# A change to a kernel

A Trainium2 kernel in raw Bass. Each change is traced through the code before it is run; then its result is given, and at the end why.

## The reference

~~~python
import numpy as np
import jax
import jax.numpy as jnp
def _softmax(x, axis=-1):
    return jax.nn.softmax(x, axis=axis)
def _gelu(x):
    return jax.nn.gelu(x, approximate=True)
def _silu(x):
    return jax.nn.silu(x)
def _sigmoid(x):
    return jax.nn.sigmoid(x)
def _layernorm(x, axis=-1, eps=1e-5):
    m = jnp.mean(x, axis=axis, keepdims=True)
    v = jnp.var(x, axis=axis, keepdims=True)
    return (x - m) / jnp.sqrt(v + eps)
def _scatter_add(tgt, idx, src, axis=0):
    return tgt.at[idx].add(src)
def _segment_sum(src, seg, n):
    return jax.ops.segment_sum(src, seg, n)
kernel_name = 'mk_adj_preln_d1_adj_256_0c8b20'
def setup_inputs(seed: int = 0):
    np.random.seed(seed)
    _w = jnp.asarray
    def _rec_inputs():
        import jax
        import jax.numpy as jnp
        _gk = jax.random.key(seed)
        x = -0.0002928 + 1 * jax.random.normal(jax.random.fold_in(_gk, 1), (8192, 256), jnp.float32)
        _a = jax.random.bernoulli(jax.random.fold_in(_gk, 2), 0.00195312, (8192, 8192))
        adj = _a.astype(jnp.int32)
        return x, adj
    x, adj = _rec_inputs()
    def _L0_gnn_setup():
        import jax, jax.numpy as jnp
        import numpy as np
        N = 16384
        F_IN = 256
        F_OUT = 256
        key = jax.random.key(seed)
        k1, k2, k3 = jax.random.split(key, 3)
        x = jax.random.normal(k1, (N, F_IN), dtype=jnp.float32)
        adj = jax.random.randint(k2, (N, N), 0, 2, dtype=jnp.int32)
        stdv = np.sqrt(6.0 / (2 * F_IN + F_OUT)).astype(np.float32)
        weight = jax.random.uniform(k3, (2 * F_IN, F_OUT), dtype=jnp.float32, minval=-stdv, maxval=stdv)
        bias = jnp.zeros((F_OUT,), dtype=jnp.float32)
        return {'x': x, 'adj': adj, 'weight': weight, 'bias': bias}
    _L0_gnn_all = _L0_gnn_setup()
    _L0_gnn_in = {k: v for k, v in _L0_gnn_all.items() if k in ('weight', 'bias', )}
    del _L0_gnn_all
    return {
        "x": x,
        "adj": adj,
        "L0_gnn_weight": _L0_gnn_in["weight"],
        "L0_gnn_bias": _L0_gnn_in["bias"],
    }
def reference(x, adj, L0_gnn_weight, L0_gnn_bias):
    import jax
    import jax.numpy as jnp
    def _L0_gnn_ref(x, adj, weight, bias):
        import jax, jax.numpy as jnp
        import numpy as np
        N = 16384
        F_IN = 256
        F_OUT = 256
        a = adj.astype(x.dtype)
        deg = jnp.sum(a, axis=1, keepdims=True)
        x1 = a @ x / deg
        n_x = jnp.concatenate([x1, x], axis=1)
        return n_x @ weight + bias
    h = jnp.maximum(_layernorm(x, axis=-1), 0.0)
    x = x + _L0_gnn_ref(h, adj, L0_gnn_weight, L0_gnn_bias)
    return x
_drawn_inputs = setup_inputs
def setup_inputs(seed=0):
    import zlib
    import numpy as np
    out = dict(_drawn_inputs(seed))
    spreads = {'L0_gnn_bias': (0.0, 0.1)}
    factors = {}
    for name, (base, spread) in spreads.items():
        noise = np.random.default_rng([zlib.crc32(name.encode()), seed]).standard_normal(out[name].shape)
        drawn = base * np.exp(spread * noise) if base else spread * noise
        out[name] = jnp.asarray(drawn.astype(out[name].dtype))
    for name, factor in factors.items():
        out[name] = (out[name] * factor).astype(out[name].dtype)
    return out
~~~

## The kernel

This version passes the check below. Lines that stand in the diff are not repeated here, as marked.

~~~python
import concourse.bass as bass
from concourse import mybir
from contextlib import ExitStack
def graph_layer_kernel(nc: bass.Bass, x: bass.AP, adj: bass.AP, weight: bass.AP, bias: bass.AP, out: bass.AP):
    fp32, fp16, bf16 = mybir.dt.float32, mybir.dt.float16, mybir.dt.bfloat16
    i32, u32 = mybir.dt.int32, mybir.dt.uint32
    ALU = mybir.AluOpType
    ACT = mybir.ActivationFunctionType
    P = 128
    N, F = x.shape
    FO = weight.shape[1]
    Q = 4
    K = P // Q
    NT = N // P
    PAIRS = NT // 2
    C = N // Q
# ... lines 17 to 32 stand in the diff
            return ctx.enter_context(nc.sbuf_tensor(name, shape, dt))
        def ps(name, shape, dt):
# ... lines 35 to 57 stand in the diff
        wrec = sb("wrec", [P, 1], fp32)
        wscale = sb("wscale", [P, 1], fp32)
        unscale = sb("unscale", [P, 1], fp32)
        ident = sb("ident", [P, P], fp16)
        fold = sb("fold", [P, P], bf16)
        gmask = sb("gmask", [P, 3, Q], fp32)
        rowsum = sb("rowsum", [P, 2, Q], fp32)
        rest = sb("rest", [P, 2, Q], fp32)
        sumparts = sb("sumparts", [P, 2, 3, Q], bf16)
        zero = sb("zero", [P, Q], fp32)
        degq = sb("degq", [P, 3 * Q], fp32)
        deg = sb("deg", [P, 1], fp32)
        rdeg = sb("rdeg", [P, 2], fp32)
        stats = sb("stats", [P, 2, XB, 6], fp32)
        mv = sb("mv", [P, NB, XB, 2], fp32)
        var = sb("var", [P, NB, XB], fp32)
        mneg = sb("mneg", [P, NB, XB], fp32)
        std = sb("std", [P, NB, XB], fp32)
        r0 = sb("r0", [P, NB, XB], fp32)
# ... lines 77 to 90 stand in the diff
        stats_v = sem("stats_v")
        std_ready = sem("std_ready")
        recip_ready = sem("recip_ready")
# ... lines 94 to 104 stand in the diff
        deg_done = sem("deg_done")
        deg_read = sem("deg_read")
        deg_sum = sem("deg_sum")
        rdeg_ready = sem("rdeg_ready")
# ... lines 109 to 125 stand in the diff
                eng.wait_ge(s, v)
        def load_adj(eng, t, e, h, quadrants):
            for q in quadrants:
                eng.dma_start(stage[K * q:K * q + K, e, h, :, :],
                              adj_v[t, e, q, :, 2 * h:2 * h + 2, :]).then_inc(staged[e][h], 16)
        block = ctx.enter_context(nc.Block())
# ... lines 132 to 142 stand in the diff
                    load_adj(sp, t, e, h, quadrants)
            def load_xt(t):
                after(sp, fin_done, t * 2)
# ... lines 146 to 172 stand in the diff
                for g in range(Q):
                    sp.dma_start(out_v[PAIRS - 1, g, :, e, :], res[K * g:K * g + K, e, :]).then_inc(last_sent, 16)
            sp.wait_ge(last_sent, 2 * 16 * Q)
        @block.gpsimd
        def _(pool):
            made = [0]
            def step(ins):
                made[0] += 1
                ins.then_inc(cstep, 1)
                pool.wait_ge(cstep, made[0])
            step(pool.memset(ident[:, :], 0.0))
            step(pool.memset(fold[:, :], 0.0))
            step(pool.memset(gmask[:, :, :], 0.0))
            step(pool.memset(zero[:, :], 0.0))
            for m, d in [(ident, 0)] + [(fold, d) for d in range(1 - Q, Q)]:
                step(pool.affine_select(out=m[:, :], in_=m[:, :], compare_op=ALU.not_equal, fill=1.0,
                                        base=-K * d, pattern=[[-1, P]], channel_multiplier=1))
            for g in range(Q):
                last = pool.memset(gmask[K * g:K * g + K, :, g], 1.0)
            last.then_inc(consts, 1)
            def norm_scale(b):
                pool.wait_ge(recip_ready, b + 1)
                step(pool.tensor_tensor(r1[:, b], r0[:, b], r0[:, b], ALU.mult))
                step(pool.tensor_tensor(r1[:, b], r1[:, b], var[:, b], ALU.mult))
# ... lines 197 to 207 stand in the diff
                n = t * 8 + 4 * e
                rows, left, parts = rowsum[:, e], rest[:, e], sumparts[:, e]
                pool.tensor_tensor(parts[:, 0], rows, zero[:, :], ALU.add).then_inc(split_step, 1)
                pool.wait_ge(split_step, n + 1)
                pool.tensor_tensor(left, rows, parts[:, 0], ALU.subtract).then_inc(split_step, 1)
                pool.wait_ge(split_step, n + 2)
                pool.tensor_tensor(parts[:, 1], left, zero[:, :], ALU.add).then_inc(split_step, 1)
                pool.wait_ge(split_step, n + 3)
# ... lines 216 to 238 stand in the diff
            def send(t):
# ... lines 240 to 253 stand in the diff
        def _(act):
# ... lines 255 to 267 stand in the diff
                after(act, group_done, t * 8 + (4 * e + g - 1))
                if g == 0:
                    after(act, sums_split, t * 2 + (e - 1))
                nc.scalar.activation(cast[:, g % 2], stage[:, e, g // 2, g % 2], ACT.Copy,
                                     accum_out=rowsum[:, e, g:g + 1]).then_inc(cast_done, 1)
# ... lines 273 to 285 stand in the diff
            def tile(t, e, loading=True):
                cast_group(t, e, 0)
                cast_group(t, e, 1)
                scale_low(t - 1, e)
                if loading:
# ... lines 291 to 309 stand in the diff
                tile(t, 0)
                tile(t, 1)
            tile(PAIRS - 1, 0, loading=False)
# ... lines 313 to 319 stand in the diff
            def step(ins):
# ... lines 321 to 342 stand in the diff
                    after(dve, agg_done, t * 2 + (e - 1))
                nc.vector.transpose(adjT[:, e, :, g, :], cast32[:, g % 2].rearrange("p (t k) -> p t k", k=K))\
                  .then_inc(group_done, 1)
            def degree(t, e):
                dve.wait_ge(deg_done, t * 2 + (e + 1))
                nc.vector.tensor_tensor(degq[:, :], p_deg[:, 0:3 * Q], gmask[:, :, :].rearrange("p a g -> p (a g)"),
                                        ALU.mult).then_inc(deg_read, 1)
                dve.wait_ge(deg_read, t * 2 + (e + 1))
# ... lines 351 to 430 stand in the diff
            def degree(t, e):
                pe.wait_ge(sums_split, t * 2 + (e + 1))
# ... lines 433 to 507 stand in the diff
    import numpy as _np
    import concourse.bacc as _bacc
    from concourse import mybir as _mybir
    from concourse.bass_utils import run_bass_kernel_spmd as _run
    nc = _bacc.Bacc("TRN2", target_bir_lowering=False, num_devices=1)
    arrays, args = {}, []
    for name in _INS:
        a = _np.ascontiguousarray(inputs[name])
        arrays[f"in_{name}_dram"] = a
        args.append(nc.dram_tensor(f"in_{name}_dram", a.shape, _mybir.dt.from_np(a.dtype), kind="ExternalInput").ap())
    for i, (shape, dtype) in enumerate(_OUTS):
        dt = _mybir.dt.from_np(_np.dtype(dtype))
        args.append(nc.dram_tensor(f"out_{i}_dram", shape, dt, kind="ExternalOutput").ap())
    graph_layer_kernel(nc, *args)
    r = _run(nc, [arrays], core_ids=[0])
    return r.results[0]["out_0_dram"]
~~~

## The check

Each version is built for the chip and then run in the instruction-level simulator with its race detector on. The run must end, and the outputs must be finite and agree with the reference within bounds. A version can fail by a data race, a semaphore race, a deadlock, NaN or inf, wrong values, a read of memory that it has not written, or a refusal by the build. The simulator fills memory that was never written with NaN and refuses most reads of bytes that still belong to an earlier tile.

## Change 1, to the kernel above

~~~diff
--- before.py
+++ after.py
@@ -17,16 +17,20 @@
     FC = F // P
     SCALE = 2.0 ** 11
     EPS = 1e-5
-    XB = 8
+    XB = 4
     NB = NT // XB
-    NX = 3
-    ORDER = [('x', 3), ('adj', 0), ('x', 4), ('adj', 1), ('x', 5), ('x', 6), ('adj', 2), ('x', 7), ('adj', 3)]
-    WITH = [[], [0, 1], [], [2, 3], [], [4, 5], [6, 7], []]
-    assert Q == 4 and F == 256 and FO == 256 and F * SCALE ** 2 < 65504 ** 2 and len(WITH) == NB
+    STATS, NORM, RELU, HIGH, LOW, TRANS, EVAC, AGG = 7, 5, 4, 3, 2, 1, -1, -8
+    STEPS = range(-STATS, PAIRS - EVAC)
+    CAST_AT = {0: 0, 2: 1, 4: 2, 6: 3, 22: 4, 24: 5, 29: 6, 31: 7}
+    DEG_AT = 10
+    ORDER = [('x', b) for b in range(1, 6)] + [('adj', 0), ('x', 6), ('x', 7), ('adj', 1)] + \
+            [('x', b) for b in range(8, NB)]
+    assert Q == 4 and F == 256 and FO == 256 and F * SCALE ** 2 < 65504 ** 2 and NB == 16
     adj_v = adj.rearrange("(g t k e) (q c) -> t e q k g c", g=Q, k=K, e=2, q=Q)
-    xt_v = x.rearrange("(g t k e) f -> t g k e f", g=Q, k=K, e=2)
+    xt_v = out.rearrange("(g t k e) f -> t g k e f", g=Q, k=K, e=2)
     out_v = out.rearrange("(g t k e) f -> t g k e f", g=Q, k=K, e=2)
     xb_v = x.rearrange("(g b t k e) f -> b g k t (e f)", g=Q, b=NB, k=K, e=2)
+    z_v = out.rearrange("(g b t k e) f -> b g k t (e f)", g=Q, b=NB, k=K, e=2)
     ctx = ExitStack()
     with ctx:
         def sb(name, shape, dt):
@@ -35,23 +39,24 @@
             return ctx.enter_context(nc.psum_tensor(name, shape, dt))
         def sem(name):
             return ctx.enter_context(nc.semaphore(name))
-        hparts = sb("hparts", [P, NT, 2 * F], fp16)
+        gparts = sb("gparts", [P, NT, 2 * F], fp16)
         stage = sb("stage", [P, 2, 2, 2, C], i32)
         cast = sb("cast", [P, 2, C], fp16)
         adjT = sb("adjT", [P, 2, PAIRS, Q, K], u32)
-        work = sb("work", [P, NX * XB * F], fp32)
-        xwork = work[:, :].rearrange("p (n t f) -> p n t f", n=NX, t=XB)
-        xadj = adjT[:, 1].rearrange("p t g k -> p (t g k)").bitcast(fp32).rearrange("p (n t f) -> p n t f", n=2, t=XB)
-        xb = [xwork[:, b] for b in range(NX)] + [xadj[:, 0], xadj[:, 1]] + [xwork[:, b] for b in range(NX)]
+        xlast = sb("xlast", [P, 4 * XB * F], fp32)
+        work = sb("work", [P, 8 * F], fp32)
+        regions = [adjT[:, 1].rearrange("p t g k -> p (t g k)").bitcast(fp32)] + \
+                  [stage[:, 1, h].rearrange("p g c -> p (g c)").bitcast(fp32) for h in range(2)] + [xlast[:, :]]
+        xb = [r.rearrange("p (n t f) -> p n t f", n=4, t=XB)[:, i] for r in regions for i in range(4)]
+        wsb = xlast[:, 3 * XB * F:].rearrange("p (c s f) -> p c s f", c=FC, s=2)
+        hf = work[:, :].rearrange("p (n t f) -> p n t f", n=4, t=2)
         xt = work[:, 0:2 * F].rearrange("p (n f) -> p n f", n=2)
         res = work[:, 2 * F:4 * F].rearrange("p (n f) -> p n f", n=2)
-        aggp = work[:, 4 * F:6 * F].bitcast(fp16).rearrange("p (n a f) -> p n a f", n=2, a=2)
-        tsb = work[:, 6 * F:10 * F].bitcast(fp16).rearrange("p (n c a m) -> p n c a m", n=2, c=2 * FC, a=2)
-        low = work[:, 10 * F:11 * F]
-        aggf = work[:, 11 * F:12 * F]
-        wsb = sb("wsb", [P, 2 * FC, FO], fp32)
+        low = work[:, 4 * F:5 * F]
+        aggf = work[:, 5 * F:6 * F]
+        hT = sb("hT", [P, 2, 2, FC, 2, P], fp16)
+        wparts = sb("wparts", [P, 2, FC, 2 * FO], fp16)
         biasb = sb("biasb", [P, 2, FO], fp32)
-        wparts = sb("wparts", [P, 2 * FC, 2, FO], fp16)
         wmax = sb("wmax", [P, 1], fp32)
         wtop = sb("wtop", [P, 1], fp32)
         wpow = sb("wpow", [P, 1], fp32)
@@ -77,14 +82,16 @@
         r1 = sb("r1", [P, NB, XB], fp32)
         rs = sb("rs", [P, NB, XB], fp32)
         nb = sb("nb", [P, NB, XB], fp32)
-        p_agg = [ps(f"p_agg{i}", [P, 2 * F], fp32) for i in range(2)]
-        p_t = [ps(f"p_t{i}", [P, 2 * FC, 2, P], fp16) for i in range(2)]
-        p_out = [ps(f"p_out{i}", [P, 512], fp32) for i in range(2)]
+        p_agg0 = ps("p_agg0", [P, 2 * F], fp32)
         p_deg = ps("p_deg", [P, 512], fp32)
+        p_t = [ps(f"p_t{i}", [P, 2, FC, 2, P], fp16) for i in range(2)]
+        p_gz = [ps(f"p_gz{i}", [P, 2, 2 * FO], fp32) for i in range(2)]
+        p_agg = [p_agg0, p_gz[0][:, 0]]
         adj16 = adjT[:, :, :, :, :].bitcast(fp16).rearrange("p s t g (k e) -> p s t (g k) e", e=2)
         cast32 = cast[:, :, :].bitcast(u32)
         x_in = [sem(f"x_in{b}") for b in range(NB)]
         w_in = sem("w_in")
+        bias_in = sem("bias_in")
         staged = [[sem(f"staged{e}{h}") for h in range(2)] for e in range(2)]
         consts = sem("consts")
         cstep = sem("cstep")
@@ -94,11 +101,20 @@
         wmax_ready = sem("wmax_ready")
         wtop_ready = sem("wtop_ready")
         wscale_ready = sem("wscale_ready")
+        w_scaled = sem("w_scaled")
+        w_high = sem("w_high")
         w_ready = sem("w_ready")
         norm_ready = sem("norm_ready")
         relu_done = sem("relu_done")
         high_done = sem("high_done")
         h_ready = sem("h_ready")
+        hT_done = sem("hT_done")
+        hT_ready = sem("hT_ready")
+        gz_done = sem("gz_done")
+        g_high = sem("g_high")
+        z_done = sem("z_done")
+        g_ready = sem("g_ready")
+        z_sent = [sem(f"z_sent{r}") for r in range(4)]
         cast_done = sem("cast_done")
         group_done = sem("group_done")
         sums_split = sem("sums_split")
@@ -109,17 +125,13 @@
         agg_done = sem("agg_done")
         low_ready = sem("low_ready")
         agg_sum = sem("agg_sum")
-        agg_high = sem("agg_high")
-        agg_ready = sem("agg_ready")
-        t_done = sem("t_done")
-        t_ready = sem("t_ready")
-        out_done = sem("out_done")
         fin_done = sem("fin_done")
         xt_in = sem("xt_in")
         xt_ready = sem("xt_ready")
         sent = sem("sent")
         last_sent = sem("last_sent")
         split_step = sem("split_step")
+        wstep = sem("wstep")
         vstep = sem("vstep")
         def after(eng, s, v):
             if not isinstance(v, int) or v > 0:
@@ -132,11 +144,16 @@
         @block.sync
         def _(sp):
             def load_x(b):
-                if b >= NX + 2:
-                    sp.wait_ge(h_ready, b - NX - 1)
+                if b == NB - 1:
+                    sp.wait_ge(w_ready, 1)
                 for g in (0, 2, 1, 3):
                     sp.dma_start(xb[b][K * g:K * g + K].rearrange("p (t e) f -> p t (e f)", e=2),
                                  xb_v[b, g]).then_inc(x_in[b], 16)
+            def store_z(b):
+                sp.wait_ge(z_done, 2 * b + 2)
+                for g in (0, 2, 1, 3):
+                    sp.dma_start(z_v[b, g], xb[b][K * g:K * g + K].rearrange("p (t e) f -> p t (e f)", e=2))\
+                      .then_inc(z_sent[b // 4], 16)
             def load_tile(t, e, quadrants=(0, 1)):
                 for h in range(2):
                     sp.wait_ge(cast_done, t * 8 + (4 * e + 2 * h + 2 - 8))
@@ -146,27 +163,31 @@
                 for g in range(Q):
                     sp.dma_start(xt[K * g:K * g + K], xt_v[t, g]).then_inc(xt_in, 16)
             load_x(0)
-            load_x(1)
-            load_x(2)
+            for s in range(2):
+                sp.dma_start(wsb[:, :, s, :], weight.rearrange("(s c p) f -> s p c f", s=2, p=P)[s]).then_inc(w_in, 16)
             for kind, i in ORDER:
                 if kind == "x":
                     load_x(i)
                 else:
-                    load_adj(sp, 0, i // 2, i % 2, (0, 2, 1, 3))
-            sp.dma_start(wsb[:, :, :], weight.rearrange("(c p) f -> p c f", p=P)).then_inc(w_in, 16)
+                    load_adj(sp, 0, 0, i, (0, 2, 1, 3))
             for e in range(2):
-                sp.dma_start(biasb[:, e], bias.rearrange("(a f) -> a f", a=1).broadcast_to([P, FO])).then_inc(w_in, 16)
+                sp.dma_start(biasb[:, e], bias.rearrange("(a f) -> a f", a=1).broadcast_to([P, FO]))\
+                  .then_inc(bias_in, 16)
+            for b in range(NB):
+                store_z(b)
+                if b in (8, 12):
+                    h = (b - 8) // 4
+                    sp.wait_ge(z_sent[h + 1], 4 * 16 * Q)
+                    load_adj(sp, 0, 1, h, (0, 2, 1, 3))
             load_tile(1, 0, (0, 2, 1, 3))
+            for r in range(4):
+                sp.wait_ge(z_sent[r], 4 * 16 * Q)
+            load_xt(0)
             load_tile(1, 1, (0, 2, 1, 3))
-            sp.wait_ge(h_ready, NB)
-            load_xt(0)
-            load_tile(2, 0)
-            load_tile(2, 1)
-            with sp.Fori(3, PAIRS) as t:
+            with sp.Fori(2, PAIRS) as t:
                 load_tile(t, 0)
-                load_xt(t - 2)
                 load_tile(t, 1)
-            load_xt(PAIRS - 2)
+                load_xt(t - 1)
             load_xt(PAIRS - 1)
             for e in range(2):
                 sp.wait_ge(fin_done, NT - 1 + e)
@@ -197,11 +218,10 @@
                 step(pool.tensor_scalar(r1[:, b], r1[:, b], -0.5 * SCALE, 1.5 * SCALE, ALU.mult, ALU.add))
                 step(pool.tensor_tensor(rs[:, b], r1[:, b], r0[:, b], ALU.mult))
                 pool.tensor_tensor(nb[:, b], mneg[:, b], rs[:, b], ALU.mult).then_inc(norm_ready, 1)
-            def low_part(b):
-                pool.wait_ge(high_done, b + 1)
-                hp = hparts[:, XB * b:XB * b + XB, :]
-                pool.tensor_tensor(hp[:, :, F:2 * F], xb[b], hp[:, :, 0:F],
-                                   ALU.subtract).then_inc(h_ready, 1)
+            def low_part(q):
+                pool.wait_ge(high_done, q + 1)
+                gp = gparts[:, 2 * q:2 * q + 2]
+                pool.tensor_tensor(gp[:, :, F:2 * F], hf[:, q % 4], gp[:, :, 0:F], ALU.subtract).then_inc(h_ready, 1)
             def split_sums(t, e):
                 pool.wait_ge(cast_done, t * 8 + (4 * e + 4))
                 after(pool, deg_done, t * 2 + (e - 1))
@@ -216,23 +236,17 @@
                 pool.tensor_tensor(left, left, parts[:, 1], ALU.subtract).then_inc(split_step, 1)
                 pool.wait_ge(split_step, n + 4)
                 pool.tensor_tensor(parts[:, 2], left, zero[:, :], ALU.add).then_inc(sums_split, 1)
-            norm_scale(0)
-            for b in range(NB):
-                if b + 1 < NB:
-                    norm_scale(b + 1)
-                low_part(b)
-                if b == 4:
+            for p in STEPS:
+                if p == 1 - STATS:
+                    pool.wait_ge(wmax_ready, 1)
+                    pool.partition_all_reduce(wtop[:, :], wmax[:, :], P, bass.bass_isa.ReduceOp.max)\
+                        .then_inc(wtop_ready, 1)
+                if (p + NORM) % 2 == 0 and 0 <= p + NORM < PAIRS:
+                    norm_scale((p + NORM) // 2)
+                if 0 <= p + LOW < PAIRS:
+                    low_part(p + LOW)
+                if p == DEG_AT:
                     split_sums(0, 0)
-                if b == NB - 1:
-                    split_sums(0, 1)
-            pool.wait_ge(wmax_ready, 1)
-            pool.partition_all_reduce(wtop[:, :], wmax[:, :], P, bass.bass_isa.ReduceOp.max).then_inc(wtop_ready, 1)
-            split_sums(1, 0)
-            pool.wait_ge(wscale_ready, 1)
-            step(pool.tensor_scalar(wsb[:, :, :], wsb[:, :, :], wscale[:, 0:1], None, ALU.mult))
-            step(pool.tensor_copy(wparts[:, :, 0, :], wsb[:, :, :]))
-            pool.tensor_tensor(wparts[:, :, 1, :], wsb[:, :, :], wparts[:, :, 0, :],
-                               ALU.subtract).then_inc(w_ready, 1)
             def add_bias(t):
                 pool.wait_ge(xt_in, t * (16 * Q) + 16 * Q)
                 pool.tensor_tensor(xt[:, :, :], xt[:, :, :], biasb[:, :, :], ALU.add).then_inc(xt_ready, 1)
@@ -240,14 +254,17 @@
                 pool.wait_ge(fin_done, t * 2 + 2)
                 for g in range(Q):
                     pool.dma_start(out_v[t, g], res[K * g:K * g + K]).then_inc(sent, 16)
+            split_sums(0, 1)
+            pool.wait_ge(bias_in, 32)
             add_bias(0)
+            split_sums(1, 0)
             split_sums(1, 1)
+            send(0)
             with pool.Fori(2, PAIRS) as t:
+                add_bias(t - 1)
                 split_sums(t, 0)
-                send(t - 2)
-                add_bias(t - 1)
                 split_sums(t, 1)
-            send(PAIRS - 2)
+                send(t - 1)
             add_bias(PAIRS - 1)
             pool.wait_ge(sent, 16 * Q * (PAIRS - 1))
         @block.scalar
@@ -255,13 +272,23 @@
             def sqrt_var(b):
                 act.wait_ge(stats_v, b + 1)
                 nc.scalar.activation(std[:, b], var[:, b], ACT.Sqrt).then_inc(std_ready, 1)
-            def relu(b, part=range(XB)):
+            def relu(q):
+                b = q // 2
                 act.wait_ge(norm_ready, b + 1)
-                for i in part:
-                    last = nc.scalar.activation(xb[b][:, i], xb[b][:, i], ACT.Relu,
+                after(act, h_ready, q - 3)
+                for e in range(2):
+                    i = 2 * (q % 2) + e
+                    last = nc.scalar.activation(hf[:, q % 4, e], xb[b][:, i], ACT.Relu,
                                                 bias=nb[:, b, i:i + 1], scale=rs[:, b, i:i + 1])
-                if part[-1] == XB - 1:
-                    last.then_inc(relu_done, 1)
+                last.then_inc(relu_done, 1)
+            def copy_hT(q):
+                act.wait_ge(hT_done, q + 1)
+                after(act, gz_done, q - 1)
+                nc.scalar.activation(hT[:, q % 2], p_t[q % 2][:, :, :, :, :], ACT.Copy).then_inc(hT_ready, 1)
+            def high_g(q):
+                act.wait_ge(z_done, q + 1)
+                nc.scalar.activation(gparts[:, 2 * q:2 * q + 2, 0:F], p_gz[q % 2][:, :, 0:F], ACT.Copy,
+                                     scale=1.0 / (SCALE * F)).then_inc(g_high, 1)
             def cast_group(t, e, g):
                 if g % 2 == 0:
                     act.wait_ge(staged[e][g // 2], t * (16 * Q) + 16 * Q)
@@ -273,13 +300,9 @@
             def scale_low(t, e):
                 act.wait_ge(agg_done, t * 2 + (e + 1))
                 act.wait_ge(rdeg_ready, t * 2 + (e + 1))
-                after(act, agg_ready, t * 2 + e)
+                after(act, agg_sum, t * 2 + e)
                 nc.scalar.activation(low, p_agg[e][:, F:2 * F], ACT.Copy,
                                      scale=rdeg[:, e:e + 1]).then_inc(low_ready, 1)
-            def copy_t(t, e):
-                act.wait_ge(t_done, t * 2 + (e + 1))
-                after(act, out_done, t * 2 + (e - 1))
-                nc.scalar.activation(tsb[:, e], p_t[e][:, :, :, :], ACT.Copy).then_inc(t_ready, 1)
             def load_half(t, e, h):
                 act.wait_ge(cast_done, t * 8 + (4 * e + 2 * h + 2 - 8))
                 load_adj(act, t, e, h, (2, 3))
@@ -291,19 +314,22 @@
                     load_half(t + 1, e, 0)
                 cast_group(t, e, 2)
                 cast_group(t, e, 3)
-                copy_t(t - 1, e)
                 if loading:
                     load_half(t + 1, e, 1)
-            sqrt_var(0)
-            relu(0, range(XB // 2))
-            sqrt_var(1)
-            relu(0, range(XB // 2, XB))
-            for b in range(1, NB):
-                if b + 1 < NB:
-                    sqrt_var(b + 1)
-                relu(b)
-                for i in WITH[b]:
-                    cast_group(0, i // Q, i % Q)
+            for p in STEPS:
+                if (p + NORM) % 2 == 0 and 0 <= p + NORM < PAIRS:
+                    sqrt_var((p + NORM) // 2)
+                if p == -NORM + 1:
+                    act.wait_ge(wscale_ready, 1)
+                    nc.scalar.activation(wsb, wsb, ACT.Copy, scale=wscale[:, 0:1]).then_inc(w_scaled, 1)
+                if 0 <= p + TRANS < PAIRS:
+                    copy_hT(p + TRANS)
+                if 0 <= p + EVAC < PAIRS:
+                    high_g(p + EVAC)
+                if 0 <= p + RELU < PAIRS:
+                    relu(p + RELU)
+                if p in CAST_AT:
+                    cast_group(0, CAST_AT[p] // Q, CAST_AT[p] % Q)
             tile(1, 0)
             tile(1, 1)
             with act.Fori(2, PAIRS - 1) as t:
@@ -313,7 +339,6 @@
             tile(PAIRS - 1, 1, loading=False)
             for e in range(2):
                 scale_low(PAIRS - 1, e)
-                copy_t(PAIRS - 1, e)
         @block.vector
         def _(dve):
             steps = [0]
@@ -321,22 +346,36 @@
                 steps[0] += 1
                 ins.then_inc(vstep, 1)
                 dve.wait_ge(vstep, steps[0])
-            def norm_stats(b):
-                dve.wait_ge(x_in[b], 16 * Q)
-                for i in range(XB):
+            def norm_stats(q):
+                b = q // 2
+                if q % 2 == 0:
+                    dve.wait_ge(x_in[b], 16 * Q)
+                for i in range(2 * (q % 2), 2 * (q % 2) + 2):
                     last = nc.vector.bn_stats(stats[:, b % 2, i], xb[b][:, i])
                 step(last)
-                for i in range(XB):
-                    last = nc.vector.bn_aggr(mv[:, b, i], stats[:, b % 2, i])
-                step(last)
-                nc.vector.tensor_scalar(var[:, b], mv[:, b, :, 1], EPS, None, ALU.add).then_inc(stats_v, 1)
-                step(nc.vector.tensor_scalar(mneg[:, b], mv[:, b, :, 0], -1.0, None, ALU.mult))
+                if q % 2 == 1:
+                    for i in range(XB):
+                        last = nc.vector.bn_aggr(mv[:, b, i], stats[:, b % 2, i])
+                    step(last)
+                    nc.vector.tensor_scalar(var[:, b], mv[:, b, :, 1], EPS, None, ALU.add).then_inc(stats_v, 1)
+                    step(nc.vector.tensor_scalar(mneg[:, b], mv[:, b, :, 0], -1.0, None, ALU.mult))
             def recip_std(b):
                 dve.wait_ge(std_ready, b + 1)
                 nc.vector.reciprocal(r0[:, b], std[:, b]).then_inc(recip_ready, 1)
-            def high_part(b):
-                dve.wait_ge(relu_done, b + 1)
-                nc.vector.tensor_copy(hparts[:, XB * b:XB * b + XB, 0:F], xb[b]).then_inc(high_done, 1)
+            def high_part(q):
+                dve.wait_ge(relu_done, q + 1)
+                nc.vector.tensor_copy(gparts[:, 2 * q:2 * q + 2, 0:F], hf[:, q % 4]).then_inc(high_done, 1)
+            def make_z(q):
+                dve.wait_ge(gz_done, q + 1)
+                z = xb[q // 2][:, 2 * (q % 2):2 * (q % 2) + 2]
+                nc.vector.scalar_tensor_tensor(out=z, in0=p_gz[q % 2][:, :, FO:2 * FO], scalar=unscale[:, 0:1],
+                                               in1=z, op0=ALU.mult, op1=ALU.add).then_inc(z_done, 1)
+            def low_g(q):
+                dve.wait_ge(g_high, q + 1)
+                gp = gparts[:, 2 * q:2 * q + 2]
+                nc.vector.scalar_tensor_tensor(out=gp[:, :, F:2 * F], in0=p_gz[q % 2][:, :, 0:F],
+                                               scalar=1.0 / (SCALE * F), in1=gp[:, :, 0:F],
+                                               op0=ALU.mult, op1=ALU.subtract).then_inc(g_ready, 1)
             def transpose_group(t, e, g):
                 dve.wait_ge(cast_done, t * 8 + (4 * e + g + 1))
                 if g == 0:
@@ -351,80 +390,81 @@
                 nc.vector.reduce_sum(deg[:, :], degq[:, :], axis=mybir.AxisListType.X).then_inc(deg_sum, 1)
                 dve.wait_ge(deg_sum, t * 2 + (e + 1))
                 nc.vector.reciprocal(rdeg[:, e:e + 1], deg[:, :]).then_inc(rdeg_ready, 1)
-            def scale_high(t, e):
+            def finish(t, e):
                 n = t * 2 + (e + 1)
                 dve.wait_ge(low_ready, n)
                 nc.vector.scalar_tensor_tensor(out=aggf, in0=p_agg[e][:, 0:F], scalar=rdeg[:, e:e + 1],
                                                in1=low, op0=ALU.mult, op1=ALU.add).then_inc(agg_sum, 1)
                 dve.wait_ge(agg_sum, n)
-                after(dve, t_done, t * 2 + (e - 1))
-                nc.vector.tensor_copy(aggp[:, e, 0], aggf).then_inc(agg_high, 1)
-                dve.wait_ge(agg_high, n)
-                nc.vector.tensor_tensor(aggp[:, e, 1], aggf, aggp[:, e, 0], ALU.subtract).then_inc(agg_ready, 1)
-            def scale_weight():
-                dve.wait_ge(w_in, 48)
-                nc.vector.tensor_reduce(wmax[:, :], wsb[:, :, :], mybir.AxisListType.XY, ALU.max,
-                                        apply_absolute_value=True).then_inc(wmax_ready, 1)
-            def scale_weight_factors():
+                if e == 0:
+                    dve.wait_ge(xt_ready, t + 1)
+                    after(dve, sent, t * (16 * Q))
+                nc.vector.tensor_tensor(res[:, e], aggf, xt[:, e], ALU.add).then_inc(fin_done, 1)
+            def largest_weight():
+                dve.wait_ge(w_in, 32)
+                nc.vector.tensor_reduce(wmax[:, :], wsb.rearrange("p c s f -> p (c s) f"), mybir.AxisListType.XY,
+                                        ALU.max, apply_absolute_value=True).then_inc(wmax_ready, 1)
+            def scale_factors():
                 dve.wait_ge(wtop_ready, 1)
                 step(nc.vector.tensor_scalar(wtop[:, :], wtop[:, :], 2.0 ** -100, None, ALU.max))
                 step(nc.vector.tensor_scalar(wpow[:, :].bitcast(i32), wtop[:, :].bitcast(i32), 0x7F800000, None,
                                              ALU.bitwise_and))
                 step(nc.vector.reciprocal(wrec[:, :], wpow[:, :]))
-                step(nc.vector.tensor_scalar(unscale[:, :], wpow[:, :], 2.0 ** -14 / SCALE, None, ALU.mult))
-                nc.vector.tensor_scalar(wscale[:, :], wrec[:, :], 2.0 ** 14, None, ALU.mult).then_inc(wscale_ready, 1)
-            def finish(t, e):
-                dve.wait_ge(out_done, t * 2 + (e + 1))
-                if e == 0:
-                    dve.wait_ge(xt_ready, t + 1)
-                    after(dve, sent, t * (16 * Q))
-                nc.vector.scalar_tensor_tensor(out=res[:, e], in0=p_out[e][:, 0:FO], scalar=unscale[:, 0:1],
-                                               in1=xt[:, e], op0=ALU.mult, op1=ALU.add).then_inc(fin_done, 1)
-            def tile(t, e, finishing=True):
+                step(nc.vector.tensor_scalar(wscale[:, :], wrec[:, :], 2.0 ** 14, None, ALU.mult))
+                nc.vector.tensor_scalar(unscale[:, :], wpow[:, :], 2.0 ** -14 / SCALE, None, ALU.mult)\
+                  .then_inc(wscale_ready, 1)
+                step(nc.vector.tensor_scalar(gmask[:, :, :], gmask[:, :, :], wscale[:, 0:1], 1.0 / F,
+                                             ALU.mult, ALU.mult))
+            def split_weight():
+                dve.wait_ge(w_scaled, 1)
+                wp = wparts.rearrange("p a c (s f) -> p a c s f", s=2)
+                nc.vector.tensor_copy(wp[:, 0], wsb).then_inc(w_high, 1)
+                dve.wait_ge(w_high, 1)
+                nc.vector.tensor_tensor(wp[:, 1], wsb, wp[:, 0], ALU.subtract).then_inc(w_ready, 1)
+            def tile(t, e):
                 transpose_group(t, e, 0)
-                scale_high(t - 1, e)
+                finish(t - 1, e)
                 transpose_group(t, e, 1)
                 degree(t - 1 + e, 1 - e)
                 transpose_group(t, e, 2)
                 transpose_group(t, e, 3)
-                if finishing:
-                    finish(t - 2 + e, 1 - e)
             dve.wait_ge(consts, 1)
-            norm_stats(0)
-            recip_std(0)
-            norm_stats(1)
-            for b in range(NB):
-                if b + 1 < NB:
-                    recip_std(b + 1)
-                if b + 2 < NB:
-                    norm_stats(b + 2)
-                high_part(b)
-                for i in WITH[b]:
-                    if i == Q:
-                        degree(0, 0)
-                        dve.wait_ge(h_ready, NX + 2)
-                    transpose_group(0, i // Q, i % Q)
-            scale_weight()
-            tile(1, 0, finishing=False)
-            scale_weight_factors()
+            for p in STEPS:
+                if p == 1 - STATS:
+                    largest_weight()
+                if p == 3 - STATS:
+                    scale_factors()
+                if p == 5 - STATS:
+                    split_weight()
+                if 0 <= p + EVAC < PAIRS:
+                    make_z(p + EVAC)
+                if 0 <= p + HIGH < PAIRS:
+                    high_part(p + HIGH)
+                if 0 <= p + STATS < PAIRS:
+                    norm_stats(p + STATS)
+                if 0 <= p + EVAC < PAIRS:
+                    low_g(p + EVAC)
+                if (p + NORM) % 2 == 0 and 0 <= p + NORM < PAIRS:
+                    recip_std((p + NORM) // 2)
+                if p in CAST_AT:
+                    if CAST_AT[p] == Q:
+                        dve.wait_ge(z_sent[0], 4 * 16 * Q)
+                    transpose_group(0, CAST_AT[p] // Q, CAST_AT[p] % Q)
+                if p == DEG_AT + 2:
+                    degree(0, 0)
+            tile(1, 0)
             tile(1, 1)
-            tile(2, 0)
-            tile(2, 1)
-            with dve.Fori(3, PAIRS) as t:
+            with dve.Fori(2, PAIRS) as t:
                 tile(t, 0)
                 tile(t, 1)
-            T = PAIRS
-            scale_high(T - 1, 0)
-            degree(T - 1, 1)
-            finish(T - 2, 1)
-            scale_high(T - 1, 1)
-            finish(T - 1, 0)
-            finish(T - 1, 1)
+            finish(PAIRS - 1, 0)
+            degree(PAIRS - 1, 1)
+            finish(PAIRS - 1, 1)
         @block.tensor
         def _(pe):
             def products(e, tiles):
                 for j in tiles:
-                    last = nc.tensor.matmul(p_agg[e][:, :], adj16[:, e, j // 2, :, j % 2], hparts[:, j, :],
+                    last = nc.tensor.matmul(p_agg[e][:, :], adj16[:, e, j // 2, :, j % 2], gparts[:, j, :],
                                             start=(j == 0), stop=(j == NT - 1))
                 if tiles[-1] == NT - 1:
                     last.then_inc(agg_done, 1)
@@ -433,75 +473,60 @@
                 after(pe, deg_read, t * 2 + e)
                 nc.tensor.matmul(p_deg[:, 0:3 * Q], fold[:, :], sumparts[:, e].rearrange("p a g -> p (a g)"),
                                  start=True, stop=True).then_inc(deg_done, 1)
-            def transpose_h(t, e):
-                after(pe, t_ready, t * 2 + (e - 1))
-                for c in range(FC):
-                    for part in range(2):
-                        nc.tensor.transpose(p_t[e][:, FC + c, part, :],
-                                            hparts[:, t * 2 + e, part * F + c * P:part * F + (c + 1) * P],
-                                            ident[:, :])
-            def transpose_agg(t, e):
-                pe.wait_ge(agg_ready, t * 2 + (e + 1))
-                for c in range(FC):
-                    for part in range(2):
-                        last = nc.tensor.transpose(p_t[e][:, c, part, :], aggp[:, e, part, c * P:(c + 1) * P],
-                                                   ident[:, :])
-                last.then_inc(t_done, 1)
-            def weigh(t, e):
-                pe.wait_ge(t_ready, t * 2 + (e + 1))
-                after(pe, fin_done, t * 2 + (e - 1))
-                terms = [(c, a, b) for c in range(2 * FC) for a, b in ((0, 0), (1, 0), (0, 1))]
-                for n, (c, a, b) in enumerate(terms):
-                    last = nc.tensor.matmul(p_out[e][:, 0:FO], tsb[:, e, c, a, :], wparts[:, c, b, :],
-                                            start=(n == 0), stop=(n == len(terms) - 1))
-                last.then_inc(out_done, 1)
-            def first_weigh():
-                pe.wait_ge(w_ready, 1)
-                weigh(0, 0)
-            def tile(t, e, work):
+            def transpose_h(q):
+                pe.wait_ge(h_ready, q + 1)
+                after(pe, hT_ready, q - 1)
+                for e in range(2):
+                    for c in range(FC):
+                        for part in range(2):
+                            last = nc.tensor.transpose(
+                                p_t[q % 2][:, e, c, part, :],
+                                gparts[:, 2 * q + e, part * F + c * P:part * F + (c + 1) * P], ident[:, :])
+                last.then_inc(hT_done, 1)
+            def weigh(q):
+                pe.wait_ge(hT_ready, q + 1)
+                after(pe, g_ready, q - 1)
+                terms = [(c, a, b) for c in range(FC) for a, b in ((0, 0), (1, 0), (0, 1))]
+                for e in range(2):
+                    for n, (c, a, b) in enumerate(terms):
+                        last = nc.tensor.matmul(p_gz[q % 2][:, e], hT[:, q % 2, e, c, a, :], wparts[:, b, c, :],
+                                                start=(n == 0), stop=(n == len(terms) - 1))
+                last.then_inc(gz_done, 1)
+            def tile(t, e, degrees):
                 pe.wait_ge(group_done, t * 8 + (4 * e + 4))
+                after(pe, agg_sum, t * 2 + (e - 1))
                 at = 0
-                for j, job in work:
+                for j, t_d, e_d in degrees:
                     products(e, range(at, j))
-                    job()
+                    degree(t_d, e_d)
                     at = j
                 products(e, range(at, NT))
-            def steady(t, e, last=False):
-                tile(t, e, [(20, lambda: transpose_agg(t - 1 + e, 1 - e)),
-                            (44, lambda: weigh(t - 1 + e, 1 - e)),
-                            (50, lambda: transpose_h(t, e))] +
-                     [(56, lambda: degree(t + e, 1 - e))] * (not last))
+            def steady(t, e):
+                tile(t, e, [(56, t + e, 1 - e)])
             pe.wait_ge(consts, 1)
-            pe.wait_ge(group_done, Q)
-            for b in range(NB - 2):
-                pe.wait_ge(h_ready, b + 1)
-                products(0, range(XB * b, XB * b + XB))
-                if b == 4:
+            for p in range(-TRANS, PAIRS - AGG):
+                if 0 <= p + TRANS < PAIRS:
+                    transpose_h(p + TRANS)
+                if p == 0:
+                    pe.wait_ge(w_ready, 1)
+                if 0 <= p < PAIRS:
+                    weigh(p)
+                if p == DEG_AT + 1:
                     degree(0, 0)
-            pe.wait_ge(group_done, 2 * Q)
-            products(1, range(XB))
-            degree(0, 1)
-            for b in (NB - 2, NB - 1):
-                pe.wait_ge(h_ready, b + 1)
-                products(0, range(XB * b, XB * b + XB))
-                if b == NB - 2:
-                    products(1, range(XB, 3 * XB))
-            products(1, range(3 * XB, NT))
-            transpose_h(0, 0)
-            transpose_h(0, 1)
-            tile(1, 0, [(8, lambda: degree(1, 0)), (16, lambda: transpose_agg(0, 0)), (40, first_weigh),
-                        (44, lambda: transpose_agg(0, 1)), (58, lambda: degree(1, 1)),
-                        (60, lambda: transpose_h(1, 0))])
-            tile(1, 1, [(4, lambda: weigh(0, 1)), (20, lambda: transpose_agg(1, 0)),
-                        (44, lambda: weigh(1, 0)), (50, lambda: transpose_h(1, 1)),
-                        (56, lambda: degree(2, 0))])
+                q = p + AGG
+                if q == 0:
+                    pe.wait_ge(group_done, Q)
+                if 0 <= q < PAIRS:
+                    pe.wait_ge(g_ready, q + 1)
+                    products(0, [2 * q, 2 * q + 1])
+            tile(0, 1, [(8, 0, 1), (56, 1, 0)])
+            steady(1, 0)
+            steady(1, 1)
             with pe.Fori(2, PAIRS - 1) as t:
                 steady(t, 0)
                 steady(t, 1)
             steady(PAIRS - 1, 0)
-            steady(PAIRS - 1, 1, last=True)
-            transpose_agg(PAIRS - 1, 1)
-            weigh(PAIRS - 1, 1)
+            tile(PAIRS - 1, 1, [])
 _INS = ['x', 'adj', 'L0_gnn_weight', 'L0_gnn_bias']
 _OUTS = [((8192, 256), 'float32')]
 def kernel(**inputs):
~~~

### Trace

1. Hunks in order.
 - Constants: XB=4, NB=16, a step schedule (STEPS, CAST_AT, DEG_AT, ORDER); `xt_v` now views `out`, and `z_v` is new.
 - SBUF: `gparts`, `xlast`, `hT`, reshaped `wparts`, x blocks in `adjT[:,1]`, `stage[:,1]` and `xlast`; `hf` shares `work` with xt, res, low and aggf.
 - PSUM: `p_agg0`, `p_deg`, two `p_t`, two double-bank `p_gz`, with `p_agg[1]` inside `p_gz[0]`.
 - Semaphores: hT_*, gz_done, g_*, z_done, z_sent[4], w_scaled, w_high, bias_in; the t_* and out_done ones go.
 - SP: z stores, later adj loads, and xt from `out`.
 - Pool, ACT, DVE and PE: a skewed prologue computing g=h@W1 and z=x+h@W2, then a shorter steady loop.

2. Space. Large tensors after: 65536 + 65536 + 8192 + 32768 + 16384 + 8192 + 4096 + 4096 + 2048 = 206848. Before: 65536 + 65536 + 8192 + 32768 + 24576 + 4096 + 2048 + 4096 = 206848. `stats` shrinks from 384 to 192 and NB*XB stays 64. Adding ident and fold (512), stats (192), mv (512), seven 256-byte arrays (1792) and about 260 of small ones gives near 210120 against the about 208 KiB the Trainium skill's SBUF page leaves. PSUM banks: 1+1+2+4 = 8, exactly full, each `p_gz[i][:, e]` one 2 KiB bank.

3. Does an x block lose data early? Each region has 4096 words, four blocks of 1024. `wsb` is `xlast[:, 3072:]`, the space of xb[15]. `load_x(15)` waits `w_ready` 1, set by the last reader; that waited `w_high`, and ACT's scaling came before through `w_scaled`. DVE reaches `split_weight` at p=-2, needing x only through block 2 (norm_stats(4) at p=-3), which SP loads earlier. Closed without a cycle.

4. First trips. p=-7: norm_stats(0). p=-6: largest_weight waits w_in 32 (two DMAs), norm_stats(1) raises stats_v to 1. p=-5: ACT sqrt(0), DVE recip(0), Pool norm_scale(0). p=-4: DVE scale_factors needs wtop_ready, from Pool at -6; ACT scales wsb, then relu(0). p=-3: high_part(0). p=-2: low_part(0). PE p=-1: transpose_h(0); ACT p=-1: copy_hT(0). PE p=0: w_ready, weigh(0). p=1: make_z(0), high_g(0), low_g(0). Every wait looks to an earlier step, or an earlier line of the same step.

5. Is `unscale` read stale by make_z? Its write raises `wscale_ready`, ACT waits that and raises `w_scaled`, and DVE waits it before any make_z. Ordered.

6. Middle trip p=18. `relu(22)` waits h_ready 19, so low_part(18), the last user of hf[22%4=2], is finished; low_part itself waited high_done. copy_hT(19) waits gz_done 18, freeing hT[1] from weigh(17). transpose_h(19) waits hT_ready 18, freeing p_t[1]. weigh(18) waits g_ready 17, so low_g(16) has left p_gz[0].

7. PSUM collision between ACT and DVE on p_gz? make_z reads first; `act.wait_ge(z_done, q + 1)` holds high_g; `dve.wait_ge(g_high, q + 1)` holds low_g. The three readers are serial, and PE waits g_ready. This satisfies the bank rule of the Trainium skill's PSUM page.

8. Does g overwrite h in gparts before h is used? high_g(q) follows z_done, hence gz_done, hT_ready, hT_done and h_ready: the transposes and low_part have read it. Aggregation reads after g_ready q+1. p_agg0 accumulates j=0..63 with one start, alone in its bank.

9. Second adj tile into memory that held x. SP stores z(8) on z_done 18 (DVE p=18), then waits z_sent[1] 256 = 4 blocks × 4 DMAs × 16 before filling stage[:,1,0]. After b=12 (z_done 26) it waits z_sent[2] and fills stage[:,1,1]. Casts come at p=22, 24, 29, 31, after those DVE steps. `transpose_group(0,1,0)` overwrites adjT[:,1] only after z_sent[0] 256. Only full totals are ever waited, so partial DMA completions cannot mislead.

10. xt from `out`. SP waits all four z_sent before `load_xt(0)`. That implies z_done 32, so every hf use behind it is over before xt replaces hf[0]. Both z_v and xt_v map block row (b,t) to pair 2b+t. send(0) waits fin_done 2, which needs xt_ready, hence xt_in: the DRAM write follows both the z store and its read. low and aggf (hf[2]) begin after agg_done 1, which needs every g_ready.

11. p_agg[1] is p_gz[0][:,0]. tile(0,1) starts with no agg_sum wait (value 0). Its guard is the loop before: PE waited g_ready 32, covering make_z, high_g and low_g of q=30. Later tiles wait agg_sum t*2+e-1, and agg_sum is raised by the read of the high half after low_ready of the low half. Closed.

12. Transition deadlock? PE tile(0,1) at j=8 needs sums_split 2: Pool after cast_done 8. At j=56 degree(1,0) needs sums_split 3, behind `add_bias(0)` (SP, all z sent) and cast_done 12. cast(1,0,3) needs group_done 10, DVE's transpose_group(1,0,1) after finish(0,0), which needs agg_done 1 and rdeg_ready 1 (degree(0,0) at p=12). deg_read 2 comes from degree(0,1) on DVE, satisfied by j=8. No cycle.

13. Steady and last trips. SP at t=2 loads xt(1) after cast_done 16 and fin_done 2; Pool add_bias(1) wants xt_in 128; finish(1,0) wants sent 64 from send(0). At the end load_xt(31) waits fin_done 62, finish(31,0) wants xt_ready 32 and sent 1984 = 31×64, then degree(31,1) gives rdeg_ready 64 for scale_low(31,1). The old DVE waits on out_done go with p_out itself.

14. Values. PSUM g carries SCALE·wscale; scaling by 1/(SCALE·F) leaves g·wscale/F, at most about 2^15, inside fp16. gmask is multiplied by wscale/F, so rdeg cancels it. z uses unscale = 1/(SCALE·wscale). Weight half s=0 multiplies the aggregate, s=1 the node itself, as the reference has it; x and bias each enter once.

15. Operands: make_z and low_g each have one PSUM input, Pool touches only SBUF, matmul outputs are at most 512 fp32. `wparts.rearrange` on a handle agrees with the documented form.

16. Forecast: no fault remains. The riskiest access is the reuse of x blocks as adj staging and adjT, closed by the full z_sent totals; the p_gz[0] alias is closed by g_ready 32. A pass is expected.

Verdict before the run: it passes the check (chance of passing: 88 in 100).

### Result

The version passed the check.

## Why change 1 passed

A near version failed with a data race:

~~~text
PsumBankConflict: PSUM bank conflict (core 0): Activation READ(p_gz0) and the earlier DVE READ(p_gz0) both use PSUM bank 4, partitions 0-31, and nothing orders them: the earlier instruction is DVE instruction #58 and engine Activation is only synchronized with DVE instructions through #55.
[cut]
~~~

From that version to this one:

~~~diff
--- before.py
+++ after.py
@@ -287,5 +287,5 @@
                 nc.scalar.activation(hT[:, q % 2], p_t[q % 2][:, :, :, :, :], ACT.Copy).then_inc(hT_ready, 1)
             def high_g(q):
-                act.wait_ge(gz_done, q + 1)
+                act.wait_ge(z_done, q + 1)
                 nc.scalar.activation(gparts[:, 2 * q:2 * q + 2, 0:F], p_gz[q % 2][:, :, 0:F], ACT.Copy,
                                      scale=1.0 / (SCALE * F)).then_inc(g_high, 1)
@@ -439,9 +439,10 @@
                 if 0 <= p + EVAC < PAIRS:
                     make_z(p + EVAC)
-                    low_g(p + EVAC)
                 if 0 <= p + HIGH < PAIRS:
                     high_part(p + HIGH)
                 if 0 <= p + STATS < PAIRS:
                     norm_stats(p + STATS)
+                if 0 <= p + EVAC < PAIRS:
+                    low_g(p + EVAC)
                 if (p + NORM) % 2 == 0 and 0 <= p + NORM < PAIRS:
                     recip_std((p + NORM) // 2)
~~~

The easiest place to break is the evacuation of `p_gz`, which two engines read. `make_z(q)` on DVE reads `p_gz[q % 2][:, :, FO:2 * FO]`, and `high_g(q)` on ACT reads columns `0:F` of the same banks. Different columns give no protection: the Trainium skill's PSUM page keys collisions by bank and 32-partition quadrant, and counts read against read.

The line that orders them is `act.wait_ge(z_done, q + 1)`, because `make_z` raises `z_done`. `low_g` then waits `g_high`, and `weigh(q)` waits `g_ready` at `q - 1` before rewriting that slot. The chain is make_z, high_g, low_g, next weigh.

In the near version `high_g` waited `gz_done`, the same event that releases `make_z`, so both could start together. The message reports this: an Activation read and DVE read #58 of `p_gz0`, bank 4, with ACT synchronized only through DVE #55. It names no functions. Counted from the printed code without waits, DVE #58 is `make_z(0)`, and #55 is the write of `var` whose `stats_v` ACT waits in `sqrt_var(3)`, just before `high_g(0)`; so the pair is `high_g(0)` and `make_z(0)`. The first hunk removes the conflict. The second only moves `low_g` later on DVE, where the same wait guards it.

The checker's message and the skill page agree on the rule. This kernel on a chip: not run.

The trace in hindsight. The forecast was right. Step 7 decided it: it listed the three readers of `p_gz` and quoted both waits that make them serial, which is the order the near version lacked. Step 6 closed the slot reuse with g_ready 17 at p=18, and step 11 the alias of `p_agg[1]` with g_ready 32. The simulator's pass agrees with its finding of no deadlock in steps 12 and 13 and of safe staging over x blocks in step 9. Step 2's total is rounded: the printed tensors come to 210116 bytes per partition.

To carry over. When a change lets two engines evacuate parts of one PSUM bank in the same 32-partition quadrant, check that one reader is ordered after the other's completion, as by a wait on its semaphore; a wait by both on the producing matmul leaves read against read unordered, even on disjoint columns.
